# Constant set-up on the Pool queue of the attention phase: ordering of the mask fills and the count of the set-up semaphore

A Trainium2 kernel in raw Bass, reviewed for correctness before it was run.

## The reference

~~~python
import numpy as np
import jax
import jax.numpy as jnp
def _softmax(x, axis=-1):
    return jax.nn.softmax(x, axis=axis)
def _gelu(x):
    return jax.nn.gelu(x, approximate=True)
def _silu(x):
    return jax.nn.silu(x)
def _sigmoid(x):
    return jax.nn.sigmoid(x)
def _layernorm(x, axis=-1, eps=1e-05):
    m = jnp.mean(x, axis=axis, keepdims=True)
    v = jnp.var(x, axis=axis, keepdims=True)
    return (x - m) / jnp.sqrt(v + eps)
def _scatter_add(tgt, idx, src, axis=0):
    return tgt.at[idx].add(src)
def _segment_sum(src, seg, n):
    return jax.ops.segment_sum(src, seg, n)
kernel_name = 'mk_hybrid_d1_jaxref_r4_5007ac'
def setup_inputs(seed: int=0):
    np.random.seed(seed)
    _w = jnp.asarray
    def _L0_attn_a_setup():
        import jax, jax.numpy as jnp
        import numpy as np
        key = jax.random.key(seed)
        k1, k2 = jax.random.split(key, 2)
        B, T, C = (8, 512, 256)
        x = jax.random.normal(k1, (B, T, C), dtype=jnp.float32)
        W = jax.random.normal(k2, (C, C), dtype=jnp.float32) * (1.0 / np.sqrt(C))
        b = jnp.zeros((C,), dtype=jnp.float32)
        return {'x': x, 'W': W, 'b': b}
    _L0_attn_a_in = _L0_attn_a_setup()
    def _L0_attn_b_setup():
        import jax, jax.numpy as jnp
        import numpy as np
        B, S, HID = (2, 1024, 256)
        NH, HD, W = (16, 64, 128)
        ROPE_THETA = 10000.0
        def _apply_rope(x):
            s, d = (x.shape[2], x.shape[3])
            pos = jnp.arange(s, dtype=jnp.float32)
            inv_freq = 1.0 / ROPE_THETA ** (jnp.arange(0, d, 2, dtype=jnp.float32) / d)
            ang = pos[:, None] * inv_freq[None, :]
            cos = jnp.tile(jnp.cos(ang), (1, 2))[None, None]
            sin = jnp.tile(jnp.sin(ang), (1, 2))[None, None]
            x1, x2 = jnp.split(x, 2, axis=-1)
            rot = jnp.concatenate([-x2, x1], axis=-1)
            return x * cos + rot * sin
        key = jax.random.key(seed)
        ks = jax.random.split(key, 9)
        sc = 0.02
        return {'hidden_states': jax.random.normal(ks[0], (B, S, HID), dtype=jnp.float32), 'Wq': jax.random.normal(ks[1], (NH * HD, HID), dtype=jnp.float32) * sc, 'bq': jnp.zeros((NH * HD,), dtype=jnp.float32), 'Wk': jax.random.normal(ks[2], (NH * HD, HID), dtype=jnp.float32) * sc, 'bk': jnp.zeros((NH * HD,), dtype=jnp.float32), 'Wv': jax.random.normal(ks[3], (NH * HD, HID), dtype=jnp.float32) * sc, 'bv': jnp.zeros((NH * HD,), dtype=jnp.float32), 'Wo': jax.random.normal(ks[4], (HID, NH * HD), dtype=jnp.float32) * sc, 'bo': jnp.zeros((HID,), dtype=jnp.float32)}
    _L0_attn_b_in = _L0_attn_b_setup()
    def _L0_ffn_setup():
        import jax, jax.numpy as jnp
        import numpy as np
        DIM = 256
        def _reference_tuple_inner(x, W_r, W_k, W_v, mu_r, mu_k):
            B, T, C = x.shape
            x_prev = jnp.concatenate([jnp.zeros((B, 1, C), x.dtype), x[:, :-1, :]], axis=1)
            xr = mu_r * x + (1.0 - mu_r) * x_prev
            xk = mu_k * x + (1.0 - mu_k) * x_prev
            r = jax.nn.sigmoid(jnp.einsum('btc,dc->btd', xr, W_r))
            k = jnp.einsum('btc,dc->btd', xk, W_k)
            k_act = jnp.square(jax.nn.relu(k))
            out = r * jnp.einsum('btc,dc->btd', k_act, W_v)
            new_state = x[:, -1, :]
            return (out, new_state)
        key = jax.random.key(seed)
        ks = jax.random.split(key, 6)
        B, T, C = (8, 512, DIM)
        x = jax.random.normal(ks[0], (B, T, C), dtype=jnp.float32)
        s = 1.0 / np.sqrt(C)
        W_r = jax.random.uniform(ks[1], (C, C), jnp.float32, -s, s)
        W_k = jax.random.uniform(ks[2], (C, C), jnp.float32, -s, s)
        W_v = jax.random.uniform(ks[3], (C, C), jnp.float32, -s, s)
        mu_r = jax.random.uniform(ks[4], (C,), jnp.float32)
        mu_k = jax.random.uniform(ks[5], (C,), jnp.float32)
        return {'x': x, 'W_r': W_r, 'W_k': W_k, 'W_v': W_v, 'mu_r': mu_r, 'mu_k': mu_k}
    _L0_ffn_in = _L0_ffn_setup()
    _d = {'L0_attn_a_x': _L0_attn_a_in['x'], 'L0_attn_a_W': _L0_attn_a_in['W'], 'L0_attn_a_b': _L0_attn_a_in['b'], 'L0_attn_b_Wq': _L0_attn_b_in['Wq'], 'L0_attn_b_bq': _L0_attn_b_in['bq'], 'L0_attn_b_Wk': _L0_attn_b_in['Wk'], 'L0_attn_b_bk': _L0_attn_b_in['bk'], 'L0_attn_b_Wv': _L0_attn_b_in['Wv'], 'L0_attn_b_bv': _L0_attn_b_in['bv'], 'L0_attn_b_Wo': _L0_attn_b_in['Wo'], 'L0_attn_b_bo': _L0_attn_b_in['bo'], 'L0_ffn_W_r': _L0_ffn_in['W_r'], 'L0_ffn_W_k': _L0_ffn_in['W_k'], 'L0_ffn_W_v': _L0_ffn_in['W_v'], 'L0_ffn_mu_r': _L0_ffn_in['mu_r'], 'L0_ffn_mu_k': _L0_ffn_in['mu_k']}
    _x0 = _d['L0_attn_a_x']
    _d['L0_attn_a_x'] = jax.random.normal(jax.random.fold_in(jax.random.key(seed), 1), (4, 2048, 256), dtype=_x0.dtype)
    del _x0
    return _d
def reference(L0_attn_a_x, L0_attn_a_W, L0_attn_a_b, L0_attn_b_Wq, L0_attn_b_bq, L0_attn_b_Wk, L0_attn_b_bk, L0_attn_b_Wv, L0_attn_b_bv, L0_attn_b_Wo, L0_attn_b_bo, L0_ffn_W_r, L0_ffn_W_k, L0_ffn_W_v, L0_ffn_mu_r, L0_ffn_mu_k):
    def _L0_attn_a_ref(x, W, b):
        import jax, jax.numpy as jnp
        import numpy as np
        v = jnp.einsum('btc,dc->btd', x, W) + b
        B, T, C = x.shape
        y = jnp.broadcast_to(v[:, 1:2, :], (B, T, C))
        return y
    def _L0_attn_b_ref(hidden_states, Wq, bq, Wk, bk, Wv, bv, Wo, bo):
        import jax, jax.numpy as jnp
        import numpy as np
        B, S, HID = (2, 1024, 256)
        NH, HD, W = (16, 64, 128)
        ROPE_THETA = 10000.0
        def _apply_rope(x):
            s, d = (x.shape[2], x.shape[3])
            pos = jnp.arange(s, dtype=jnp.float32)
            inv_freq = 1.0 / ROPE_THETA ** (jnp.arange(0, d, 2, dtype=jnp.float32) / d)
            ang = pos[:, None] * inv_freq[None, :]
            cos = jnp.tile(jnp.cos(ang), (1, 2))[None, None]
            sin = jnp.tile(jnp.sin(ang), (1, 2))[None, None]
            x1, x2 = jnp.split(x, 2, axis=-1)
            rot = jnp.concatenate([-x2, x1], axis=-1)
            return x * cos + rot * sin
        b, s, _ = hidden_states.shape
        def proj(Wm, bm):
            y = hidden_states @ Wm.T + bm
            return y.reshape(b, s, NH, HD).transpose(0, 2, 1, 3)
        q = _apply_rope(proj(Wq, bq))
        k = _apply_rope(proj(Wk, bk))
        v = proj(Wv, bv)
        nb = s // W
        qb = q.reshape(b, NH, nb, W, HD)
        kb = k.reshape(b, NH, nb, W, HD)
        vb = v.reshape(b, NH, nb, W, HD)
        zpad = jnp.zeros_like(kb[:, :, :1])
        kcat = jnp.concatenate([jnp.concatenate([zpad, kb[:, :, :-1]], axis=2), kb], axis=3)
        vcat = jnp.concatenate([jnp.concatenate([zpad, vb[:, :, :-1]], axis=2), vb], axis=3)
        scale = 1.0 / jnp.sqrt(jnp.asarray(HD, dtype=q.dtype))
        scores = jnp.einsum('bhnqd,bhnkd->bhnqk', qb, kcat) * scale
        qi = jnp.arange(W)[:, None]
        kj = jnp.arange(2 * W)[None, :]
        band = (kj >= qi) & (kj <= qi + W)
        nidx = jnp.arange(nb)[:, None, None]
        valid = band[None] & ((nidx > 0) | (kj[None] >= W))
        scores = jnp.where(valid[None, None], scores, jnp.asarray(-1e+30, scores.dtype))
        attn = jax.nn.softmax(scores, axis=-1)
        ctx = jnp.einsum('bhnqk,bhnkd->bhnqd', attn, vcat)
        merged = ctx.reshape(b, NH, s, HD).transpose(0, 2, 1, 3).reshape(b, s, NH * HD)
        return merged @ Wo.T + bo
    def _L0_ffn_ref(x, W_r, W_k, W_v, mu_r, mu_k):
        import jax, jax.numpy as jnp
        import numpy as np
        DIM = 256
        def _reference_tuple_inner(x, W_r, W_k, W_v, mu_r, mu_k):
            B, T, C = x.shape
            x_prev = jnp.concatenate([jnp.zeros((B, 1, C), x.dtype), x[:, :-1, :]], axis=1)
            xr = mu_r * x + (1.0 - mu_r) * x_prev
            xk = mu_k * x + (1.0 - mu_k) * x_prev
            r = jax.nn.sigmoid(jnp.einsum('btc,dc->btd', xr, W_r))
            k = jnp.einsum('btc,dc->btd', xk, W_k)
            k_act = jnp.square(jax.nn.relu(k))
            out = r * jnp.einsum('btc,dc->btd', k_act, W_v)
            new_state = x[:, -1, :]
            return (out, new_state)
        return _reference_tuple_inner(x, W_r, W_k, W_v, mu_r, mu_k)[0]
    x = L0_attn_a_x
    x = x + _L0_attn_a_ref(_layernorm(x, axis=-1), L0_attn_a_W, L0_attn_a_b)
    x = x + _L0_ffn_ref(_layernorm(x, axis=-1), L0_ffn_W_r, L0_ffn_W_k, L0_ffn_W_v, L0_ffn_mu_r, L0_ffn_mu_k)
    x = x + _L0_attn_b_ref(_layernorm(x, axis=-1), L0_attn_b_Wq, L0_attn_b_bq, L0_attn_b_Wk, L0_attn_b_bk, L0_attn_b_Wv, L0_attn_b_bv, L0_attn_b_Wo, L0_attn_b_bo)
    x = x + _L0_ffn_ref(_layernorm(x, axis=-1), L0_ffn_W_r, L0_ffn_W_k, L0_ffn_W_v, L0_ffn_mu_r, L0_ffn_mu_k)
    return x
_drawn_inputs = setup_inputs
def setup_inputs(seed=0):
    import zlib
    import numpy as np
    out = dict(_drawn_inputs(seed))
    spreads = {'L0_attn_a_b': (0.0, 0.1),
     'L0_attn_b_bq': (0.0, 0.8),
     'L0_attn_b_bk': (0.0, 0.8),
     'L0_attn_b_bv': (0.0, 0.1),
     'L0_attn_b_bo': (0.0, 0.1)}
    factors = {'L0_attn_b_Wq': 8.0, 'L0_attn_b_Wk': 8.0, 'L0_ffn_mu_r': 5.47}
    for name, (base, spread) in spreads.items():
        noise = np.random.default_rng([zlib.crc32(name.encode()), seed]).standard_normal(out[name].shape)
        drawn = base * np.exp(spread * noise) if base else spread * noise
        out[name] = jnp.asarray(drawn.astype(out[name].dtype))
    for name, factor in factors.items():
        out[name] = (out[name] * factor).astype(out[name].dtype)
    return out
~~~

## The kernel before

This version failed with a data race:

~~~text
RaceCondition: Single-core race (core 0)
WRITE(at_masks) without proper synchronization with prior op WRITE(at_masks) which is Pool instruction #131, but this WRITE is only synchronized with Pool instructions through #128.
Prior Instruction I-3747 :  PL Memset out=[dt.float32@at_masks_set:[[512, 128], [1, 512]]] mode=Const constant=0 
Current Instruction I-3748 :  PL Memset out=[dt.float32@at_masks_set:[[512, 128], [1, 128]]] mode=Const constant=4048155338  update:S[at_made]++1
~~~

Parts that the change does not touch are left out, as marked.

~~~python
from contextlib import ExitStack
import concourse.bass as bass
import numpy as np
from concourse import mybir
F32 = mybir.dt.float32
F32R = mybir.dt.float32r
F16 = mybir.dt.float16
U32 = mybir.dt.uint32
ALU = mybir.AluOpType
ACT = mybir.ActivationFunctionType
AX = mybir.AxisListType
P = 128
BATCH, SEQ, C = 4, 2048, 256
NBLK = BATCH * SEQ // P
BPB = SEQ // P
CK = C // P
EPS = 1e-5
HEADS, HD = 16, 64
QKV = HEADS * HD
GROUP = 4
NG = HEADS // GROUP
SCALE = 1.0 / float(np.sqrt(HD))
MASKED = -1e30
W_TOP = 2.0**4
O_TOP = 2.0**10
S_LEAST = 2.0**-16
O_LEAST = 2.0**-60
BIAS_SHARE = 2.0**-8
EXPONENT = 0x7F800000
class Need:
    def __init__(self, eng):
        self.eng = eng
    def __call__(self, sem, count):
        if not isinstance(count, int) or count > 0:
            self.eng.wait_ge(sem, count)
def identity(nc, pool, tile, made, n=1):
    nc.gpsimd.memset(tile[:, :], 0.0).then_inc(made, 1)
    pool.wait_ge(made, n)
    nc.gpsimd.affine_select(out=tile[:, :], in_=tile[:, :], compare_op=ALU.not_equal, fill=1.0,
                            base=0, pattern=[[-1, P]], channel_multiplier=1).then_inc(made, 1)
def ffn_constants(nc, stack):
    def sb(what, shape, dt=F32):
        return stack.enter_context(nc.sbuf_tensor(f"ffn_{what}", shape, dt))
    return (sb("w_h", [P, 2, CK, C], F32R), sb("w_l", [P, 2, CK, C], F32R), sb("w_v", [P, CK, C]),
            sb("mu", [P, 2, CK]), sb("ident", [P, P]))
def ffn_phase(nc, sems, name, x_in, x_out, tiles, weights=None, value=None, side=None):
    CB = 4
    N = CB * P
    CHUNKS = NBLK // CB
    CPB = CHUNKS // BATCH
    SLOTS = 4
    R, K = 0, 1
    HIGH, LOW = 0, 1
    TERMS = ((HIGH, HIGH), (LOW, HIGH), (HIGH, LOW))
    def sem(what):
        return sems.enter_context(nc.semaphore(f"{name}_{what}"))
    with ExitStack() as mem:
        def sb(what, shape, dt=F32):
            return mem.enter_context(nc.sbuf_tensor(f"{name}_{what}", shape, dt))
        def bank(what):
            return mem.enter_context(nc.psum_tensor(f"{name}_{what}", [P, 2, 512], F32))
# ... lines 62 to 87 left out
        WR, WK = range(2)
# ... lines 89 to 191 left out
        def _(pool):
# ... lines 193 to 198 left out
            pool.wait_ge(ident_made, 2)
            def inverse_std(n, made):
                nc.gpsimd.tensor_tensor(veps[:, :], mv[:, :, 1], eps[:, :], ALU.add).then_inc(veps_made, 1)
                pool.wait_ge(veps_made, n)
                nc.gpsimd.tensor_tensor(rstd[:, :], veps[:, :], power[:, :], ALU.pow).then_inc(made, 1)
            first = 1 if value is not None else 0
            if value is not None:
# ... lines 206 to 266 left out
        def _(dve):
            need = Need(dve)
            def moments(src, n, made):
                for j in range(CB):
                    last = nc.vector.bn_stats(stats[:, j, :], src[:, j, :])
# ... lines 272 to 274 left out
                for j in range(CB):
                    last = nc.vector.bn_aggr(mv[:, j, :], stats[:, j, :])
                last.then_inc(made, 1)
            def shift_of(n):
                dve.wait_ge(rstd_made, n + 1)
# ... lines 280 to 508 left out
class Prepared:
    QN, KN, VN, ON = range(4)
    def __init__(self, nc, sems, held, wq_t, wk_t, wv_t, wo_t, bq, bk):
        def sb(what, shape, dt=F32):
            return held.enter_context(nc.sbuf_tensor(f"pre_{what}", shape, dt))
        def sem(what):
            return sems.enter_context(nc.semaphore(f"pre_{what}"))
# ... lines 516 to 529 left out
        self.w_up = sb("w_up", [P, 4])
        self.s_scale = sb("s_scale", [P, 1])
        self.o_down = sb("o_down", [P, 1])
        self.spill = nc.dram_tensor("w_max_of_partitions", (P, 4), F32, kind="Internal").ap()
        self.raw_in = sem("raw_in")
        self.w_maxed = sem("w_maxed")
        self.spilled = sem("spilled")
        self.all_in = sem("all_in")
        self.chain = sem("chain")
        self.w_upped = sem("w_upped")
        self.w_high = sem("w_high")
        self.w_low = sem("w_low")
    def sync_load(self, sp):
        for n, ap in enumerate(self.sources):
            sp.dma_start(self.raw[:, n, :].rearrange("p (k c) -> p k c", k=ap.shape[0] // P),
                         ap.rearrange("(k p) c -> p k c", p=P)).then_inc(self.raw_in, 16)
        for n, ap in enumerate(self.bias_sources):
            sp.dma_start(self.bias[:, n, :], ap).then_inc(self.raw_in, 16)
    def sync(self, sp, b, s):
        if b == 0 and s == 3:
            sp.wait_ge(self.w_maxed, 1)
            sp.dma_start(self.spill, self.w_max[:, :]).then_inc(self.spilled, 16)
        if b == BATCH - 1 and s == 0:
            sp.wait_ge(self.spilled, 16)
            sp.dma_start(self.w_all[:, :], self.spill.rearrange("p n -> (p n)").partition_broadcast(P))\
                .then_inc(self.all_in, 16)
    def target(self, n):
        if n == self.ON:
            return (self.wo_h[:, :, :].rearrange("p a c -> p (a c)"), self.wo_l[:, :, :].rearrange("p a c -> p (a c)"),
                    self.raw[:, n, :])
        cols = slice(n * QKV, (n + 1) * QKV)
        return (self.w_h[:, :, cols], self.w_l[:, :, cols], self.raw[:, n, :].rearrange("p (k c) -> p k c", k=CK))
    def vector(self, dve, b, s):
        nc = self.nc
        if b == 0 and s in (1, 2):
            dve.wait_ge(self.raw_in, 16 * 6)
            for n in (2 * s - 2, 2 * s - 1):
                nc.vector.tensor_reduce(self.w_max[:, n:n + 1], self.raw[:, n, :], AX.X, ALU.max,
                                        apply_absolute_value=True)
        if b == 0 and s == 3:
            nc.vector.tensor_reduce(self.b_max[:, :], self.bias[:, :, :], AX.X, ALU.max,
                                    apply_absolute_value=True).then_inc(self.chain, 1)
            dve.wait_ge(self.chain, 1)
            nc.vector.scalar_tensor_tensor(self.w_max[:, 0:2], self.b_max[:, :], BIAS_SHARE, self.w_max[:, 0:2],
                                           ALU.mult, ALU.max).then_inc(self.w_maxed, 1)
        if b == BATCH - 1 and s == 0:
            w_pow, w_up = self.w_pow, self.w_up
            dve.wait_ge(self.all_in, 16)
            nc.vector.tensor_reduce(self.w_top[:, :], self.w_all[:, :].rearrange("p (q n) -> p n q", n=4), AX.X,
                                    ALU.max).then_inc(self.chain, 1)
            dve.wait_ge(self.chain, 2)
            nc.vector.tensor_scalar(w_pow[:, :].bitcast(U32), self.w_top[:, :].bitcast(U32), EXPONENT, None,
                                    ALU.bitwise_and).then_inc(self.chain, 1)
            dve.wait_ge(self.chain, 3)
            nc.vector.tensor_scalar(w_pow[:, 0:2], w_pow[:, 0:2], S_LEAST, 1.0 / W_TOP, ALU.max, ALU.mult)
            nc.vector.tensor_scalar(w_pow[:, 2:3], w_pow[:, 2:3], O_LEAST, 1.0 / W_TOP, ALU.max, ALU.mult)
            nc.vector.tensor_scalar(w_pow[:, 3:4], w_pow[:, 3:4], O_LEAST, 1.0 / O_TOP, ALU.max,
                                    ALU.mult).then_inc(self.chain, 1)
            dve.wait_ge(self.chain, 4)
            nc.vector.reciprocal(w_up[:, :], w_pow[:, :]).then_inc(self.w_upped, 1)
            dve.wait_ge(self.w_upped, 1)
            nc.vector.tensor_scalar(self.bias[:, 0, :], self.bias[:, 0, :], w_up[:, 0:1], None, ALU.mult)
            nc.vector.tensor_scalar(self.bias[:, 1, :], self.bias[:, 1, :], w_up[:, 1:2], None, ALU.mult)
            nc.vector.scalar_tensor_tensor(self.s_scale[:, :], w_pow[:, 0:1], -SCALE, w_pow[:, 1:2], ALU.mult, ALU.mult)
            nc.vector.tensor_tensor(self.o_down[:, :], w_pow[:, 2:3], w_pow[:, 3:4], ALU.mult)
        if b == BATCH - 1:
            for n in ((), (0,), (1,), (2, 3))[s]:
                high, low, raw = self.target(n)
                dve.wait_ge(self.w_high, n + 1)
                nc.vector.scalar_tensor_tensor(low, raw, w_up_of(self, n), high, ALU.mult,
                                               ALU.subtract).then_inc(self.w_low, 1)
    def scalar(self, act, b, s):
        if b == BATCH - 1:
            for n in ((0,), (1,), (2,), (3,))[s]:
                high, low, raw = self.target(n)
                act.wait_ge(self.w_upped, 1)
                self.nc.scalar.activation(high, raw, ACT.Copy, scale=w_up_of(self, n)).then_inc(self.w_high, 1)
def w_up_of(prepared, n):
    return prepared.w_up[:, n:n + 1]
def attention_phase(nc, sems, x_in, x_out, pre, bv, bo, cos, sin):
    SB = 4
    NS = NBLK // SB
    SPB = SEQ // (SB * P)
    UNITS = NS * NG * SB
    STEPS = NS * NG
    ITER = 2 * NG * SB
    J = UNITS // ITER
    WCOLS = QKV // P
    VE = HD + 1
    HI, LO = 0, 1
    TERMS = ((HI, HI), (HI, LO), (LO, HI))
    QC, KC, VC = 0, QKV, 2 * QKV
    SLOTS = NG + 2 * SB
    HB = 4
    def sem(what):
        return sems.enter_context(nc.semaphore(f"at_{what}"))
    with ExitStack() as mem:
        def sb(what, shape, dt=F32):
            return mem.enter_context(nc.sbuf_tensor(f"at_{what}", shape, dt))
        def pb(what, shape):
            return mem.enter_context(nc.psum_tensor(f"at_{what}", shape, F32))
        w = (pre.w_h, pre.w_l)
        wo = (pre.wo_h, pre.wo_l)
        bias = pre.bias
        ct = pre.raw[:, :, :].rearrange("p a b -> p (a b)").bitcast(F16).rearrange(
            "p (r g e b a t) -> p r g e b a t", r=2, g=NG, e=2, b=SB, a=2)
        bv_cols = sb("bv_cols", [P, WCOLS])
        out_bias = sb("out_bias", [P, C])
        masks = sb("masks", [P, 2, 2 * P])
        mask_first = sb("mask_first", [P, 2 * P])
        tables = sb("tables", [P, 2, 2, SB * P])
        x_ln = sb("x_ln", [P, SB, C])
        stats = sb("stats", [P, SB, 6])
        mv = sb("mv", [P, SB, 2])
        veps = sb("veps", [P, SB])
        rstd = sb("rstd", [P, SB])
        shift = sb("shift", [P, SB])
        power = sb("power", [P, SB])
        eps = sb("eps", [P, SB])
        carrier = sb("carrier", [P, 2])
        pool_carrier = sb("pool_carrier", [P, 1])
        x_halves = sb("x_halves", [P, 2, SB, C], F16)
        xt = sb("xt", [P, 2, 2, SB, CK, P], F16)
        x_res = sb("x_res", [P, 2, C])
        k_first = sb("k_first", [P, SB * P])
        k_by = sb("k_by", [P, 4, SB * P])
        q_by = sb("q_by", [P, 4, SB * P])
        qt = sb("qt", [P, 2, 2, SB * P])
        kt = sb("kt", [P, 2, SLOTS, P])
        v_h = sb("v_h", [P, SLOTS, GROUP, VE], F16)
        v_l = sb("v_l", [P, SLOTS, GROUP, HD], F16)
        prob = sb("prob", [P, 2, GROUP, 2 * P])
        top = sb("top", [P, 2, GROUP])
        halves = sb("halves", [P, HB, 2, GROUP, 2 * P], F16)
        pt = sb("pt", [P, 2, 2, GROUP, 2, P], F16)
        inv = sb("inv", [P, GROUP, 1])
        ctx = sb("ctx", [P, 2, SB, GROUP * HD])
        c_halves = sb("c_halves", [P, 2, SB, GROUP * HD], F16)
        bv_wide = prob[:, 0, :, :].rearrange("p a (b c) -> p (a b) c", b=2)
        s_ps = pb("s_ps", [P, GROUP, 512])
        pr_ps = pb("pr_ps", [P, 2, 512])
        c_ps = pb("c_ps", [P, 512])
        o_ps = pb("o_ps", [P, 512])
        made = sem("made")
        const_in = sem("const_in")
        bv_made = sem("bv_made")
        ob_done = sem("ob_done")
        out_bias_made = sem("out_bias_made")
        mask_made = sem("mask_made")
        ln_in = sem("ln_in")
        tab_in = [sem("tab_in0"), sem("tab_in1")]
        res_in = [sem("res_in0"), sem("res_in1")]
        stored = [sem("stored0"), sem("stored1")]
        stats_made = sem("stats_made")
        mv_made = sem("mv_made")
        veps_made = sem("veps_made")
        rstd_made = sem("rstd_made")
        shift_made = sem("shift_made")
        xn_made = sem("xn_made")
        x_high = sem("x_high")
        x_low = sem("x_low")
        xt_in = [sem("xt_in0"), sem("xt_in1")]
        k_done = sem("k_done")
        q_done = sem("q_done")
        vp_done = sem("vp_done")
        k_copied = sem("k_copied")
        k_first_by = sem("k_first_by")
        k_second_by = sem("k_second_by")
        q_made = sem("q_made")
        k_roped = sem("k_roped")
        q_roped = sem("q_roped")
        k_carried = sem("k_carried")
        v_carried = sem("v_carried")
        v_high = sem("v_high")
        v_low = sem("v_low")
        s_done = sem("s_done")
        top_made = sem("top_made")
        p_made = sem("p_made")
        p_high = sem("p_high")
        p_low = sem("p_low")
        pt_in = [sem("pt_in0"), sem("pt_in1")]
        pv_done = sem("pv_done")
        inv_made = sem("inv_made")
        ctx_made = sem("ctx_made")
        ct_high = sem("ct_high")
        ct_low = sem("ct_low")
        ct_in = sem("ct_in")
        o_done = sem("o_done")
        res_biased = sem("res_biased")
        x_made = sem("x_made")
        MADE = 8
        block = mem.enter_context(nc.Block())
        def unit(j, m):
            return not isinstance(j, int) or 0 <= ITER * j + m < UNITS
        def step(j, q):
            return not isinstance(j, int) or 0 <= 8 * j + q < STEPS
        def big(j, s):
            return not isinstance(j, int) or 0 <= 2 * j + s < NS
        def over_units(slot):
            def run(eng):
                for j in (-1, 0):
                    for m in range(ITER):
                        slot(eng, j, m)
                with eng.Fori(1, J - 1) as j:
                    for m in range(ITER):
                        slot(eng, j, m)
                for m in range(ITER):
                    slot(eng, J - 1, m)
                for m in range(20):
                    slot(eng, J, m)
            return run
        def turned(j, m):
            return 16 * (ITER // 2 * j + m // 2 + 1)
        def xt_ready(j, s):
            return 16 * (j + s // 2 + 1)
        def tab_ready(j, s):
            return 32 * (j + s // 2 + 1)
        def own(q, b):
            return NG + SB * (q % 2) + b
        @block.sync
        def _(sp):
            need = Need(sp)
            sp.dma_start(bv_cols[:, :], bv).then_inc(const_in, 16)
            sp.dma_start(out_bias[:, :], bo.partition_broadcast(P)).then_inc(const_in, 16)
            def slot(j, m):
                q, b = divmod(m, 4)
                s, g = divmod(q, 4)
                n, t, S = ITER * j + m, 8 * j + q, 2 * j + s
                if g == 0 and b == 0 and big(j, s + 1):
                    sp.wait_ge(x_low, S + 2)
                    need(vp_done, 2 * NG * S)
                    sp.dma_start(xt[:, (s + 1) % 2, :, :, :, :].rearrange("p e b k t -> p (e b k) t"),
                                 x_halves[:, :, :, :].rearrange("p e b c -> p (e b c)"),
                                 transpose=True).then_inc(xt_in[(s + 1) % 2], 16)
                if g == 0 and b == 1 and big(j, s + 2):
                    need(x_low, S + 2)
                    sp.dma_start(x_ln[:, :, :], x_in[:, SB * (S + 2):SB * (S + 3), :]).then_inc(ln_in, 16)
                if g == 0 and b == 2 and big(j, s + 1):
                    need(q_made, 2 * NG * S)
                    need(k_second_by, NG * S)
                    need(k_first_by, 2 * NG * S)
                    at = SB * P * ((S + 1) % SPB)
                    for e, table in enumerate((cos, sin)):
                        sp.dma_start(tables[:, (s + 1) % 2, e, :],
                                     table[:, at:at + SB * P]).then_inc(tab_in[(s + 1) % 2], 16)
                if unit(j, m):
                    sp.wait_ge(p_low, n + 1)
                    need(pv_done, n - 1)
                    sp.dma_start(pt[:, m % 2, :, :, :, :].rearrange("p e h s t -> p (e h s) t"),
                                 halves[:, m % HB, :, :, :].rearrange("p e h k -> p (e h k)"),
                                 transpose=True).then_inc(pt_in[m % 2], 16)
                if b == 1 and step(j, q - 4):
                    i = t - 4
                    need(stored[i % 2], 16 * (i // 2))
                    sp.dma_start(x_res[:, i % 2, :], x_in[:, i, :]).then_inc(res_in[i % 2], 16)
                if b == 2 and step(j, q - 5):
                    i = t - 5
                    sp.wait_ge(x_made, i + 1)
                    sp.dma_start(x_out[:, i, :], x_res[:, i % 2, :]).then_inc(stored[i % 2], 16)
                if b == 2 and step(j, q - 1):
                    sp.wait_ge(ct_low, t)
                    need(o_done, SB * ((t - 1) // NG - 1))
                    sp.dma_start(ct[:, (q - 1) // 4 % 2, (q - 1) % 4, :, :, :, :].rearrange("p e b a t -> p (e b a) t"),
                                 c_halves[:, :, :, :].rearrange("p e b c -> p (e b c)"),
                                 transpose=True).then_inc(ct_in, 16)
            for j in range(-1, J):
                for m in range(ITER):
                    slot(j, m)
            for m in range(20):
                slot(J, m)
            for r in range(2):
                sp.wait_ge(stored[r], 16 * NBLK // 2)
        @block.gpsimd
        def _(pool):
            need = Need(pool)
            nc.gpsimd.memset(power[:, :], -0.5)
            nc.gpsimd.memset(eps[:, :], EPS).then_inc(made, 1)
            nc.gpsimd.memset(masks[:, :, :], 0.0)
            nc.gpsimd.memset(masks[:, 0, 0:P], MASKED).then_inc(made, 1)
            pool.wait_ge(made, 2)
            past = dict(compare_op=ALU.is_ge, fill=MASKED, base=0, pattern=[[1, P]], channel_multiplier=-1)
            until = dict(compare_op=ALU.is_ge, fill=MASKED, base=0, pattern=[[-1, P]], channel_multiplier=1)
            for kind, half, rule in ((0, 1, until), (1, 0, past), (1, 1, until)):
                part = masks[:, kind, half * P:(half + 1) * P]
                nc.gpsimd.affine_select(out=part, in_=part, **rule).then_inc(made, 1)
            nc.gpsimd.memset(kt[:, :, 0:NG, :], 0.0).then_inc(made, 1)
            nc.gpsimd.memset(v_h[:, 0:NG, :, 0:HD], 0.0)
            nc.gpsimd.memset(v_h[:, :, :, HD:VE], 1.0).then_inc(made, 1)
            nc.gpsimd.memset(v_l[:, 0:NG, :, :], 0.0).then_inc(made, 1)
            def carry(sem_, count, own_sem, own_count):
                pool.wait_ge(own_sem, own_count)
                nc.gpsimd.tensor_tensor(pool_carrier[:, :], eps[:, 0:1], eps[:, 0:1], ALU.add)
                pool.wait_ge(sem_, count)
                nc.gpsimd.tensor_tensor(pool_carrier[:, :], eps[:, 0:1], eps[:, 0:1], ALU.add)
            def slot(pool, j, m):
                q, b = divmod(m, 4)
                s, g = divmod(q, 4)
                t, S = 8 * j + q, 2 * j + s
                if b == 0 and step(j, q + 1):
                    par = (q + 1) % 2
                    for half, op in enumerate((ALU.subtract, ALU.add)):
                        pool.wait_ge(q_made, 2 * (t + 1) + half + 1)
                        need(s_done, 2 * (t + 1) - 2)
                        nc.gpsimd.tensor_tensor(qt[:, par, half, :], q_by[:, 2 * half, :], q_by[:, 2 * half + 1, :],
                                                op).then_inc(q_roped, 1)
                if b == 0 and step(j, q - 5):
                    pool.wait_ge(res_in[(q - 5) % 2], 16 * (4 * j + (q - 5) // 2 + 1))
                    pool.wait_ge(out_bias_made, 1)
                    nc.gpsimd.tensor_tensor(x_res[:, (q - 5) % 2, :], x_res[:, (q - 5) % 2, :], out_bias[:, :],
                                            ALU.add).then_inc(res_biased, 1)
                if b == 0 and g == 3 and big(j, s + 2):
                    pool.wait_ge(mv_made, 2 * (S + 3))
                    need(xn_made, S + 2)
                    nc.gpsimd.tensor_tensor(veps[:, :], mv[:, :, 1], eps[:, :], ALU.add).then_inc(veps_made, 1)
                    pool.wait_ge(veps_made, S + 3)
                    nc.gpsimd.tensor_tensor(rstd[:, :], veps[:, :], power[:, :], ALU.pow).then_inc(rstd_made, 1)
                if b == 1 and step(j, q):
                    carry(s_done, 2 * t + 1, k_roped, 2 * (t + 1))
                    nc.gpsimd.tensor_copy(kt[:, :, g, :], kt[:, :, own(q, SB - 1), :]).then_inc(k_carried, 1)
                if b == 3 and step(j, q):
                    carry(pv_done, 4 * t + 1, v_low, 2 * (t + 1))
                    nc.gpsimd.tensor_copy(v_h[:, g, :, :], v_h[:, own(q, SB - 1), :, :])
                    nc.gpsimd.tensor_copy(v_l[:, g, :, :], v_l[:, own(q, SB - 1), :, :]).then_inc(v_carried, 1)
                if b == 3 and step(j, q + 2):
                    r = (q + 2) // 4 % 2
                    pool.wait_ge(tab_in[r], tab_ready(j, (q + 2) // 4))
                    pool.wait_ge(k_copied, t + 3)
                    need(k_roped, 2 * (t + 2))
                    nc.gpsimd.tensor_tensor(k_by[:, 0, :], k_first[:, :], tables[:, r, 0, :], ALU.mult)\
                        .then_inc(k_first_by, 1)
                    nc.gpsimd.tensor_tensor(k_by[:, 3, :], k_first[:, :], tables[:, r, 1, :], ALU.mult)\
                        .then_inc(k_first_by, 1)
                    pool.wait_ge(k_first_by, 2 * (t + 3))
                    pool.wait_ge(k_second_by, t + 3)
                    need(s_done, 2 * (t + 2) - 2)
                    for half, op in enumerate((ALU.subtract, ALU.add)):
                        nc.gpsimd.tensor_tensor(kt[:, half, own(q, 0):own(q, 0) + SB, :].rearrange("p s t -> p (s t)"),
                                                k_by[:, 2 * half, :], k_by[:, 2 * half + 1, :],
                                                op).then_inc(k_roped, 1)
            over_units(slot)(pool)
        @block.vector
        def _(dve):
            need = Need(dve)
            nc.vector.memset(carrier[:, :], 0.0)
            dve.wait_ge(const_in, 32)
            nc.vector.tensor_copy(bv_wide[:, :, :], bv_cols[:, :].unsqueeze(2).broadcast_to([P, WCOLS, P]))\
                .then_inc(bv_made, 1)
            dve.wait_ge(ob_done, 1)
            nc.vector.tensor_tensor(out_bias[:, :], c_ps[:, 0:C], out_bias[:, :], ALU.add).then_inc(out_bias_made, 1)
            dve.wait_ge(made, MADE)
            def tops(j, m):
                dve.wait_ge(s_done, ITER // 2 * j + m // 2 + 1)
                need(p_made, ITER * j + m - 1)
                nc.vector.memset(carrier[:, 0:1], 0.0)
                mask = mask_first[:, :] if m % 16 == 0 and m // 16 % 2 == 0 else masks[:, 1, :]
                for h in range(GROUP):
                    last = nc.vector.tensor_tensor_reduce(
                        out=prob[:, m % 2, h, :], in0=s_ps[:, h, m % 2 * 2 * P:(m % 2 + 1) * 2 * P], in1=mask,
                        scale=pre.s_scale[:, :], scalar=3e38, op0=ALU.add, op1=ALU.min,
                        accum_out=top[:, m % 2, h:h + 1])
                last.then_inc(top_made, 1)
            def p_low_of(j, m):
                dve.wait_ge(p_high, ITER * j + m + 1)
                nc.vector.tensor_tensor(halves[:, m % HB, 1, :, :], prob[:, m % 2, :, :], halves[:, m % HB, 0, :, :],
                                        ALU.subtract).then_inc(p_low, 1)
            def context(j, m):
                q, b = divmod(m, 4)
                dve.wait_ge(pv_done, ITER * j + m + 1)
                src = c_ps[:, 0:GROUP * VE].rearrange("p (h d) -> p h d", d=VE)
                nc.vector.reciprocal(inv[:, :, :], src[:, :, HD:VE]).then_inc(inv_made, 1)
                dve.wait_ge(inv_made, ITER * j + m + 1)
                need(ct_low, 8 * j + q - 1)
                nc.vector.tensor_tensor(ctx[:, q % 2, b, :].rearrange("p (h d) -> p h d", d=HD),
                                        src[:, :, 0:HD], inv[:, :, :].broadcast_to([P, GROUP, HD]),
                                        ALU.mult).then_inc(ctx_made, 1)
            def moments(j, s, part):
                S = 2 * j + s
                dve.wait_ge(ln_in, 16 * (S + 1))
                nc.vector.memset(carrier[:, 1:2], 0.0)
                for blk in (2 * part, 2 * part + 1):
                    last = nc.vector.bn_stats(stats[:, blk, :], x_ln[:, blk, :])
                last.then_inc(stats_made, 1)
                dve.wait_ge(stats_made, 2 * S + part + 1)
                need(rstd_made, S)
                nc.vector.memset(carrier[:, 1:2], 0.0)
                for blk in (2 * part, 2 * part + 1):
                    last = nc.vector.bn_aggr(mv[:, blk, :], stats[:, blk, :])
                last.then_inc(mv_made, 1)
            def rotated(out, src, bias_at, table, made_):
                return nc.vector.scalar_tensor_tensor(out, src, bias_at, table, ALU.add, ALU.mult)
            def slot(dve, j, m):
                q, b = divmod(m, 4)
                s, g = divmod(q, 4)
                t, S = 8 * j + q, 2 * j + s
                if unit(j, m + 1):
                    tops(j, m + 1)
                if unit(j, m):
                    p_low_of(j, m)
                if unit(j, m - 2):
                    context(j, m - 2)
                if b == 0 and g >= 2 and big(j, s + 2):
                    moments(j, s + 2, g - 2)
                if b == 0 and g == 0 and big(j, s + 1):
                    dve.wait_ge(x_high, S + 2)
                    nc.vector.tensor_tensor(x_halves[:, 1, :, :], x_ln[:, :, :], x_halves[:, 0, :, :],
                                            ALU.subtract).then_inc(x_low, 1)
                if b == 1 and g == 3 and big(j, s + 2):
                    dve.wait_ge(rstd_made, S + 3)
                    need(xn_made, S + 2)
                    nc.vector.scalar_tensor_tensor(shift[:, :], mv[:, :, 0], -1.0, rstd[:, :], ALU.mult,
                                                   ALU.mult).then_inc(shift_made, 1)
                if b == 1 and step(j, q - 5):
                    i, r = t - 5, (q - 5) % 2
                    dve.wait_ge(o_done, i + 1)
                    dve.wait_ge(res_biased, i + 1)
                    nc.vector.scalar_tensor_tensor(x_res[:, r, :], o_ps[:, 0:C], pre.o_down[:, :], x_res[:, r, :],
                                                   ALU.mult, ALU.add).then_inc(x_made, 1)
                if b == 1 and step(j, q + 1):
                    for half in range(2):
                        dve.wait_ge(v_high, 2 * (t + 1) + half + 1)
                        at = own(q + 1, 2 * half)
                        nc.vector.tensor_tensor(v_l[:, at:at + 2, :, :],
                                                pr_ps[:, half, :].rearrange("p (b h d) -> p b h d", b=2, d=HD),
                                                v_h[:, at:at + 2, :, 0:HD], ALU.subtract).then_inc(v_low, 1)
                if b == 2 and step(j, q - 1):
                    dve.wait_ge(ct_high, t)
                    nc.vector.tensor_tensor(c_halves[:, 1, :, :], ctx[:, (q - 1) % 2, :, :], c_halves[:, 0, :, :],
                                            ALU.subtract).then_inc(ct_low, 1)
                if b >= 2 and step(j, q + 2):
                    r, gg = (q + 2) // 4 % 2, (q + 2) % 4
                    cosines, sines = tables[:, r, 0, :], tables[:, r, 1, :]
                    dve.wait_ge(tab_in[r], tab_ready(j, (q + 2) // 4))
                    nc.vector.memset(carrier[:, 1:2], 0.0)
                    if b == 2:
                        dve.wait_ge(k_done, 2 * (t + 3))
                        need(k_roped, 2 * (t + 2))
                        second = bias[:, 1, 2 * gg + 1:2 * gg + 2]
                        nc.vector.scalar_tensor_tensor(k_by[:, 1, :], pr_ps[:, 1, :], second, sines, ALU.add, ALU.mult)
                        nc.vector.scalar_tensor_tensor(k_by[:, 2, :], pr_ps[:, 1, :], second, cosines, ALU.add,
                                                       ALU.mult).then_inc(k_second_by, 1)
                    else:
                        dve.wait_ge(q_done, 2 * (t + 3))
                        need(q_roped, 2 * (t + 2))
                        for at, half, table in ((0, 0, cosines), (1, 1, sines), (2, 1, cosines), (3, 0, sines)):
                            col = bias[:, 0, 2 * gg + half:2 * gg + half + 1]
                            last = nc.vector.scalar_tensor_tensor(q_by[:, at, :], pr_ps[:, half, :], col, table,
                                                                  ALU.add, ALU.mult)
                            if at % 2 == 1:
                                last.then_inc(q_made, 1)
                if m == ITER - 2 and (not isinstance(j, int) or j + 1 < J):
                    kind = (j + 1) % 2
                    nc.vector.tensor_copy(mask_first[:, :], masks[:, kind, :]).then_inc(mask_made, 1)
                    dve.wait_ge(mask_made, j + 2)
                    nc.vector.memset(carrier[:, 0:1], 0.0)
            over_units(slot)(dve)
        @block.scalar
        def _(act):
            need = Need(act)
            def slot(act, j, m):
                q, b = divmod(m, 4)
                s, g = divmod(q, 4)
                t, S = 8 * j + q, 2 * j + s
                if unit(j, m + 1):
                    n, u = ITER * j + m + 1, m + 1
                    act.wait_ge(top_made, n + 1)
                    for h in range(GROUP):
                        last = nc.scalar.activation(prob[:, u % 2, h, :], prob[:, u % 2, h, :], ACT.Exp,
                                                    bias=top[:, u % 2, h:h + 1], scale=-1.0)
                    last.then_inc(p_made, 1)
                    act.wait_ge(p_made, n + 1)
# ... lines 1000 to 1033 left out
        def _(pe):
# ... lines 1035 to 1039 left out
            last.then_inc(ob_done, 1)
            pe.wait_ge(made, MADE)
            pe.wait_ge(out_bias_made, 1)
            def project(r, col, done):
# ... lines 1044 to 1130 left out
def build(nc, x, wa_t, ba, wq_t, bq, wk_t, bk, wv_t, bv, wo_t, bo, wr_t, wkk_t, wvv_t, mu_r, mu_k, cos, sin, out):
    x1 = nc.dram_tensor("x_after_ffn", (P, NBLK, C), F32, kind="Internal").ap()
    x2 = nc.dram_tensor("x_after_attention", (P, NBLK, C), F32, kind="Internal").ap()
# ... lines 1134 to 1141 left out
def rope_tables():
    freq = (1.0 / np.power(np.float32(10000.0), np.arange(0, HD, 2, dtype=np.float32) / np.float32(HD))).astype(np.float32)
    angle = np.arange(SEQ, dtype=np.float32)[:, None] * freq[None, :]
    lay = lambda a: np.ascontiguousarray(np.tile(a.astype(np.float32).T, (GROUP, 1)))
# ... lines 1146 to 1148 left out
def kernel(**inputs):
# ... lines 1150 to 1168 left out
    args = [nc.dram_tensor(f"in_{n}", v.shape, _mybir.dt.from_np(v.dtype), kind="ExternalInput").ap()
            for n, v in arrays.items()]
    out = nc.dram_tensor("out_x", (P, NBLK, C), _mybir.dt.float32, kind="ExternalOutput").ap()
# ... lines 1172 to 1176 left out
~~~

## The change

The attention phase builds its band masks on the Pool engine: it clears both mask kinds, fills the previous-block half of the first-block kind with the masked value, and cuts the triangular edges with affine selects. The change gives the clearing memset its own increment of `made` and waits for it before the overlapping fill, so that every later write to `masks` follows the clear. The total that the vector and tensor engines wait for, `MADE`, rises from 8 to 9 to match.

~~~diff
--- before.py
+++ after.py
@@ -716,9 +716,9 @@
         ct_in = sem("ct_in")
         o_done = sem("o_done")
         res_biased = sem("res_biased")
         x_made = sem("x_made")
-        MADE = 8
+        MADE = 9
         block = mem.enter_context(nc.Block())
         def unit(j, m):
             return not isinstance(j, int) or 0 <= ITER * j + m < UNITS
         def step(j, q):
@@ -803,11 +803,11 @@
         def _(pool):
             need = Need(pool)
             nc.gpsimd.memset(power[:, :], -0.5)
             nc.gpsimd.memset(eps[:, :], EPS).then_inc(made, 1)
-            nc.gpsimd.memset(masks[:, :, :], 0.0)
+            nc.gpsimd.memset(masks[:, :, :], 0.0).then_inc(made, 1)
+            pool.wait_ge(made, 2)
             nc.gpsimd.memset(masks[:, 0, 0:P], MASKED).then_inc(made, 1)
-            pool.wait_ge(made, 2)
             past = dict(compare_op=ALU.is_ge, fill=MASKED, base=0, pattern=[[1, P]], channel_multiplier=-1)
             until = dict(compare_op=ALU.is_ge, fill=MASKED, base=0, pattern=[[-1, P]], channel_multiplier=1)
             for kind, half, rule in ((0, 1, until), (1, 0, past), (1, 1, until)):
                 part = masks[:, kind, half * P:(half + 1) * P]
~~~

## The check

The check is the build for the chip, then a run in the instruction-level simulator with its race detector on. The run must end, and the outputs must be finite and agree with the reference within bounds. The ways it can end:

A. it passes
B. a data race: two accesses to the same memory (SBUF, PSUM or DRAM) that nothing orders, a PSUM bank conflict among them
C. a semaphore race: a wait that different increments can meet, or an increment or clear that is not ordered with a wait and can change what the wait sees
D. deadlock or hang: instructions wait on each other for ever, whether the build finds the cycle, the simulator stops, or the run times out
E. NaN or inf turns up in an output or on the way
F. wrong values: finite, but they differ from the reference by more than the check allows
G. a read of memory that was never written or still holds another tile's data, or an access out of bounds
H. the build refuses the kernel: no space, an operand or instruction that the hardware rules do not allow, or a check of the builder such as low-precision accumulation
I. the chip stops the program with an error

## The review, before the run

**The changed lines.** Increments of `made` are now: eps 1, clear of `masks` 2, MASKED fill 3, three affine selects 4 to 6, `kt` 7, second `v_h` memset 8, `v_l` 9. `MADE = 9` agrees. `pool.wait_ge(made, 2)` needs both the eps memset and the clear, because the fill that gives 3 comes after the wait. The reported write-after-write is therefore closed. The selects touch `[0, P:2P]`, `[1, 0:P]` and `[1, P:2P]`. They overlap the clear, which is waited for, but not the MASKED fill. The two `v_h` memsets write disjoint columns (`0:HD` and `HD:VE`). DVE reads `masks` only after `dve.wait_ge(made, MADE)`.

**Buffers checked and found ordered.**
- `prob`: `tops` for unit n waits for `p_made` n-1. The preceding `p_low_of` has already waited for the ACT copy that reads the same half.
- `halves`, four deep: by the time unit n is written, `context` has waited for `pv_done` of unit n-4. That wait implies the transposing DMA has read the older entry.
- `pt_in[m % 2]`: the DMA for unit n waits for `pv_done` n-1, so only one DMA per semaphore is in flight.
- `k_by`, `q_by`, `qt`: each rewrite waits on `k_roped`, `q_roped` or `s_done` of the earlier use.
- `mask_first`: DVE waits on its own `mask_made`, j+2, before the next reader. The copies at j = -1 to 6 give counts 1 to 8, which match.

**Doubtful: the carriers.** `carry` writes `pool_carrier` twice with only a PE wait between the writes. DVE writes `carrier[:, 1:2]` in `moments` part 0 and again in part 1, with only `ln_in` between. These are same-engine writes with no completion wait between them, the same class as the reported fault. The patterns here are identical, whereas the reported pair differed in size (512 against 128). Whether the detector accepts identical patterns cannot be settled from the code.

**Least trusted: which units get the first-block mask.** The line is `mask = mask_first[:, :] if m % 16 == 0 and m // 16 % 2 == 0 else masks[:, 1, :]`.

With `q, b = divmod(m, 4)` and `s, g = divmod(q, 4)`, the block b is innermost and the head group g comes next. `context` confirms it by writing `ctx[:, q % 2, b, :]`. Pool confirms it by carrying the last block's keys into `kt[:, :, g, :]` for each group.

A batch has SPB = 4 super-blocks, so its first block is s = 0, b = 0, j even, for every g. Those are units m = 0, 4, 8 and 12. The condition holds only for m = 0, reached as `tops(j, 32)` of the previous j. Units 4, 8 and 12 take `masks[:, 1, :]`, which admits previous-block keys with kj >= qi.

The reference masks all kj < W when nidx is 0. In the kernel, 12 of 16 heads therefore see the wrong keys in the first 128 rows of each of the 4 batches:
- Batch 0 sees zero keys with score 0. The ones column of `v_h` adds their weight to the denominator: 128 spurious keys in row 0.
- Batches 1 to 3 attend to the last block of the preceding batch, because no batch boundary in the code shown clears slot g.

Everything is finite. Values are about 0.02·16 = 0.32, and the output projection gives about 32·0.02·0.32 = 0.2. The error is therefore of order 0.1 to 0.2 in early rows of 512 of 8192, on outputs of order 1. The three-term f16 splitting elsewhere aims far below that.

**Numerics otherwise.** The negated `s_scale` with a running min gives the row maximum. -1e30 scaled stays finite, and the diagonal key is always kept, so no NaN is expected.

**Deadlock and build.** All visible waits on `made` use 2 or `MADE`. The earlier version already built, and no shape changed.

Chances: A 6%, B 26%, C 2%, D 4%, E 2%, F 55%, G 3%, H 1%, I 1%.

Forecast: F

## The result

The version failed with a data race.

~~~text
RaceCondition: Single-core race (core 0)
WRITE(at_carrier) without proper synchronization with prior op WRITE(at_carrier) which is DVE instruction #333, but this WRITE is only synchronized with DVE instructions through #332.
Prior Instruction I-4693 : DVE Memset wait:S[at_stats_made]>=1 out=[dt.float32@at_carrier_set+1:[[2, 128], [1, 1]]] mode=Const constant=0 
Current Instruction I-4697 : DVE Memset wait:S[at_ln_in]>=16 out=[dt.float32@at_carrier_set+1:[[2, 128], [1, 1]]] mode=Const constant=0 
~~~

## The repair

A later version passed the same check. Against the failing version:

~~~diff
--- before.py
+++ after.py
@@ -640,20 +640,20 @@
         tables = sb("tables", [P, 2, 2, SB * P])
         x_ln = sb("x_ln", [P, SB, C])
         stats = sb("stats", [P, SB, 6])
         mv = sb("mv", [P, SB, 2])
         veps = sb("veps", [P, SB])
         rstd = sb("rstd", [P, SB])
         shift = sb("shift", [P, SB])
         power = sb("power", [P, SB])
         eps = sb("eps", [P, SB])
-        carrier = sb("carrier", [P, 2])
-        pool_carrier = sb("pool_carrier", [P, 1])
+        carrier = sb("carrier", [P, 3])
+        pool_carrier = sb("pool_carrier", [P, 2])
         x_halves = sb("x_halves", [P, 2, SB, C], F16)
         xt = sb("xt", [P, 2, 2, SB, CK, P], F16)
         x_res = sb("x_res", [P, 2, C])
         k_first = sb("k_first", [P, SB * P])
         k_by = sb("k_by", [P, 4, SB * P])
         q_by = sb("q_by", [P, 4, SB * P])
         qt = sb("qt", [P, 2, 2, SB * P])
         kt = sb("kt", [P, 2, SLOTS, P])
         v_h = sb("v_h", [P, SLOTS, GROUP, VE], F16)
@@ -810,23 +810,22 @@
             past = dict(compare_op=ALU.is_ge, fill=MASKED, base=0, pattern=[[1, P]], channel_multiplier=-1)
             until = dict(compare_op=ALU.is_ge, fill=MASKED, base=0, pattern=[[-1, P]], channel_multiplier=1)
             for kind, half, rule in ((0, 1, until), (1, 0, past), (1, 1, until)):
                 part = masks[:, kind, half * P:(half + 1) * P]
                 nc.gpsimd.affine_select(out=part, in_=part, **rule).then_inc(made, 1)
             nc.gpsimd.memset(kt[:, :, 0:NG, :], 0.0).then_inc(made, 1)
             nc.gpsimd.memset(v_h[:, 0:NG, :, 0:HD], 0.0)
             nc.gpsimd.memset(v_h[:, :, :, HD:VE], 1.0).then_inc(made, 1)
             nc.gpsimd.memset(v_l[:, 0:NG, :, :], 0.0).then_inc(made, 1)
-            def carry(sem_, count, own_sem, own_count):
-                pool.wait_ge(own_sem, own_count)
-                nc.gpsimd.tensor_tensor(pool_carrier[:, :], eps[:, 0:1], eps[:, 0:1], ALU.add)
+            def carry(n, carried, before, sem_, count):
+                need(carried, before)
                 pool.wait_ge(sem_, count)
-                nc.gpsimd.tensor_tensor(pool_carrier[:, :], eps[:, 0:1], eps[:, 0:1], ALU.add)
+                nc.gpsimd.tensor_tensor(pool_carrier[:, n:n + 1], eps[:, 0:1], eps[:, 0:1], ALU.add)
             def slot(pool, j, m):
                 q, b = divmod(m, 4)
                 s, g = divmod(q, 4)
                 t, S = 8 * j + q, 2 * j + s
                 if b == 0 and step(j, q + 1):
                     par = (q + 1) % 2
                     for half, op in enumerate((ALU.subtract, ALU.add)):
                         pool.wait_ge(q_made, 2 * (t + 1) + half + 1)
                         need(s_done, 2 * (t + 1) - 2)
@@ -838,22 +837,22 @@
                     nc.gpsimd.tensor_tensor(x_res[:, (q - 5) % 2, :], x_res[:, (q - 5) % 2, :], out_bias[:, :],
                                             ALU.add).then_inc(res_biased, 1)
                 if b == 0 and g == 3 and big(j, s + 2):
                     pool.wait_ge(mv_made, 2 * (S + 3))
                     need(xn_made, S + 2)
                     nc.gpsimd.tensor_tensor(veps[:, :], mv[:, :, 1], eps[:, :], ALU.add).then_inc(veps_made, 1)
                     pool.wait_ge(veps_made, S + 3)
                     nc.gpsimd.tensor_tensor(rstd[:, :], veps[:, :], power[:, :], ALU.pow).then_inc(rstd_made, 1)
                 if b == 1 and step(j, q):
-                    carry(s_done, 2 * t + 1, k_roped, 2 * (t + 1))
+                    carry(0, k_carried, t, s_done, 2 * t + 1)
                     nc.gpsimd.tensor_copy(kt[:, :, g, :], kt[:, :, own(q, SB - 1), :]).then_inc(k_carried, 1)
                 if b == 3 and step(j, q):
-                    carry(pv_done, 4 * t + 1, v_low, 2 * (t + 1))
+                    carry(1, v_carried, t, pv_done, 4 * t + 1)
                     nc.gpsimd.tensor_copy(v_h[:, g, :, :], v_h[:, own(q, SB - 1), :, :])
                     nc.gpsimd.tensor_copy(v_l[:, g, :, :], v_l[:, own(q, SB - 1), :, :]).then_inc(v_carried, 1)
                 if b == 3 and step(j, q + 2):
                     r = (q + 2) // 4 % 2
                     pool.wait_ge(tab_in[r], tab_ready(j, (q + 2) // 4))
                     pool.wait_ge(k_copied, t + 3)
                     need(k_roped, 2 * (t + 2))
                     nc.gpsimd.tensor_tensor(k_by[:, 0, :], k_first[:, :], tables[:, r, 0, :], ALU.mult)\
                         .then_inc(k_first_by, 1)
@@ -864,30 +863,29 @@
                     need(s_done, 2 * (t + 2) - 2)
                     for half, op in enumerate((ALU.subtract, ALU.add)):
                         nc.gpsimd.tensor_tensor(kt[:, half, own(q, 0):own(q, 0) + SB, :].rearrange("p s t -> p (s t)"),
                                                 k_by[:, 2 * half, :], k_by[:, 2 * half + 1, :],
                                                 op).then_inc(k_roped, 1)
             over_units(slot)(pool)
         @block.vector
         def _(dve):
             need = Need(dve)
-            nc.vector.memset(carrier[:, :], 0.0)
             dve.wait_ge(const_in, 32)
             nc.vector.tensor_copy(bv_wide[:, :, :], bv_cols[:, :].unsqueeze(2).broadcast_to([P, WCOLS, P]))\
                 .then_inc(bv_made, 1)
             dve.wait_ge(ob_done, 1)
             nc.vector.tensor_tensor(out_bias[:, :], c_ps[:, 0:C], out_bias[:, :], ALU.add).then_inc(out_bias_made, 1)
             dve.wait_ge(made, MADE)
             def tops(j, m):
                 dve.wait_ge(s_done, ITER // 2 * j + m // 2 + 1)
-                need(p_made, ITER * j + m - 1)
-                nc.vector.memset(carrier[:, 0:1], 0.0)
-                mask = mask_first[:, :] if m % 16 == 0 and m // 16 % 2 == 0 else masks[:, 1, :]
+                need(p_low, ITER * j + m - 1)
+                nc.vector.memset(carrier[:, m % 2:m % 2 + 1], 0.0)
+                mask = mask_first[:, :] if m % SB == 0 and m // 16 % 2 == 0 else masks[:, 1, :]
                 for h in range(GROUP):
                     last = nc.vector.tensor_tensor_reduce(
                         out=prob[:, m % 2, h, :], in0=s_ps[:, h, m % 2 * 2 * P:(m % 2 + 1) * 2 * P], in1=mask,
                         scale=pre.s_scale[:, :], scalar=3e38, op0=ALU.add, op1=ALU.min,
                         accum_out=top[:, m % 2, h:h + 1])
                 last.then_inc(top_made, 1)
             def p_low_of(j, m):
                 dve.wait_ge(p_high, ITER * j + m + 1)
                 nc.vector.tensor_tensor(halves[:, m % HB, 1, :, :], prob[:, m % 2, :, :], halves[:, m % HB, 0, :, :],
@@ -899,25 +897,24 @@
                 nc.vector.reciprocal(inv[:, :, :], src[:, :, HD:VE]).then_inc(inv_made, 1)
                 dve.wait_ge(inv_made, ITER * j + m + 1)
                 need(ct_low, 8 * j + q - 1)
                 nc.vector.tensor_tensor(ctx[:, q % 2, b, :].rearrange("p (h d) -> p h d", d=HD),
                                         src[:, :, 0:HD], inv[:, :, :].broadcast_to([P, GROUP, HD]),
                                         ALU.mult).then_inc(ctx_made, 1)
             def moments(j, s, part):
                 S = 2 * j + s
                 dve.wait_ge(ln_in, 16 * (S + 1))
-                nc.vector.memset(carrier[:, 1:2], 0.0)
                 for blk in (2 * part, 2 * part + 1):
                     last = nc.vector.bn_stats(stats[:, blk, :], x_ln[:, blk, :])
                 last.then_inc(stats_made, 1)
                 dve.wait_ge(stats_made, 2 * S + part + 1)
                 need(rstd_made, S)
-                nc.vector.memset(carrier[:, 1:2], 0.0)
+                nc.vector.memset(carrier[:, 2:3], 0.0)
                 for blk in (2 * part, 2 * part + 1):
                     last = nc.vector.bn_aggr(mv[:, blk, :], stats[:, blk, :])
                 last.then_inc(mv_made, 1)
             def rotated(out, src, bias_at, table, made_):
                 return nc.vector.scalar_tensor_tensor(out, src, bias_at, table, ALU.add, ALU.mult)
             def slot(dve, j, m):
                 q, b = divmod(m, 4)
                 s, g = divmod(q, 4)
                 t, S = 8 * j + q, 2 * j + s
@@ -953,19 +950,18 @@
                                                 v_h[:, at:at + 2, :, 0:HD], ALU.subtract).then_inc(v_low, 1)
                 if b == 2 and step(j, q - 1):
                     dve.wait_ge(ct_high, t)
                     nc.vector.tensor_tensor(c_halves[:, 1, :, :], ctx[:, (q - 1) % 2, :, :], c_halves[:, 0, :, :],
                                             ALU.subtract).then_inc(ct_low, 1)
                 if b >= 2 and step(j, q + 2):
                     r, gg = (q + 2) // 4 % 2, (q + 2) % 4
                     cosines, sines = tables[:, r, 0, :], tables[:, r, 1, :]
                     dve.wait_ge(tab_in[r], tab_ready(j, (q + 2) // 4))
-                    nc.vector.memset(carrier[:, 1:2], 0.0)
                     if b == 2:
                         dve.wait_ge(k_done, 2 * (t + 3))
                         need(k_roped, 2 * (t + 2))
                         second = bias[:, 1, 2 * gg + 1:2 * gg + 2]
                         nc.vector.scalar_tensor_tensor(k_by[:, 1, :], pr_ps[:, 1, :], second, sines, ALU.add, ALU.mult)
                         nc.vector.scalar_tensor_tensor(k_by[:, 2, :], pr_ps[:, 1, :], second, cosines, ALU.add,
                                                        ALU.mult).then_inc(k_second_by, 1)
                     else:
                         dve.wait_ge(q_done, 2 * (t + 3))
@@ -974,19 +970,18 @@
                             col = bias[:, 0, 2 * gg + half:2 * gg + half + 1]
                             last = nc.vector.scalar_tensor_tensor(q_by[:, at, :], pr_ps[:, half, :], col, table,
                                                                   ALU.add, ALU.mult)
                             if at % 2 == 1:
                                 last.then_inc(q_made, 1)
                 if m == ITER - 2 and (not isinstance(j, int) or j + 1 < J):
                     kind = (j + 1) % 2
                     nc.vector.tensor_copy(mask_first[:, :], masks[:, kind, :]).then_inc(mask_made, 1)
                     dve.wait_ge(mask_made, j + 2)
-                    nc.vector.memset(carrier[:, 0:1], 0.0)
             over_units(slot)(dve)
         @block.scalar
         def _(act):
             need = Need(act)
             def slot(act, j, m):
                 q, b = divmod(m, 4)
                 s, g = divmod(q, 4)
                 t, S = 8 * j + q, 2 * j + s
                 if unit(j, m + 1):
~~~

## Which parts matter

Each of these was run through the same check:

- the repair without its part at lines 873 to 873 (from `nc.vector.memset(carrier[:, :], 0.0)`) of the failing version: passed the check
- the repair without its part at lines 914 to 914 (from `nc.vector.memset(carrier[:, 1:2], 0.0)`) of the failing version: passed the check
- only the part of the repair at lines 649 to 650 (from `carrier = sb("carrier", [P, 2])`) of the failing version: was refused by the build ("AssertionError: tensor_tensor free size mismatch: AP[0] has 2 elements per partition, AP[1] has 1 elements per partition /   line 869, in _: over_units(slot)(pool) /   line 732, in run: slot(eng, j, m)")
- only the part of the repair at lines 819 to 850 (from `def carry(sem_, count, own_sem, own_count):`) of the failing version: was refused by the build ("IndexError: slice (Some(1), Some(2), None) for dimension 1 is out of range [0, 1] for [128, 1] /   line 868, in _: over_units(slot)(pool) /   line 732, in run: slot(eng, j, m)")
- only the part of the repair at lines 914 to 914 (from `nc.vector.memset(carrier[:, 1:2], 0.0)`) of the failing version: was refused by the build ("IndexError: slice (Some(2), Some(3), None) for dimension 1 is out of range [0, 2] for [128, 2] /   line 984, in _: over_units(slot)(dve) /   line 732, in run: slot(eng, j, m)")
- the repair without its part at lines 649 to 650 (from `carrier = sb("carrier", [P, 2])`) of the failing version: was refused by the build ("IndexError: slice (Some(1), Some(2), None) for dimension 1 is out of range [0, 1] for [128, 1] /   line 868, in _: over_units(slot)(pool) /   line 732, in run: slot(eng, j, m)")

## Why

The fault is a pair of unordered DVE writes to one scratch column. `moments` contains `nc.vector.memset(carrier[:, 1:2], 0.0)` twice: once after the `ln_in` wait, and once after the `stats_made` wait. It is called for part 0 and then for part 1 of each super-block.

The message fixes the trip. `wait:S[at_stats_made]>=1` is `2 * S + part + 1` with S = 0 and part = 0, so the prior write is the second memset of part 0. `wait:S[at_ln_in]>=16` is `16 * (S + 1)` with S = 0. The current write is the first memset of part 1. Both lie in the prologue at j = -1: g = 2, b = 0 is m = 8, and g = 3, b = 0 is m = 12. In that range the conditions of every other DVE branch are false, so only the two `bn_aggr` of part 0 stand between the writes.

On DVE the order is as follows:

1. Part 0: memset, then two `bn_stats`, the last with `.then_inc(stats_made, 1)`.
2. `dve.wait_ge(stats_made, 1)`, then the second memset, which is #333. The wait covers work through the `bn_stats` just before it, #332.
3. Two `bn_aggr`, the last with `.then_inc(mv_made, 1)`. DVE does not wait on `mv_made`.
4. Part 1: the wait on `ln_in`, a DMA semaphore, then the first memset.

Step 4 adds no knowledge of #333, hence "only synchronized with DVE instructions through #332". Identical patterns and identical values did not excuse the pair.

The previous fault on `masks` was another write-after-write on one engine. It is not what stops this version: the `carrier` memsets stand unchanged in the earlier version, so the change did not cause this failure. The later version keeps that change (`MADE = 9` and the moved wait) and passes.

In the repair, deleting the first memset of `moments` removes the current instruction of the message. The memset that remains stands after `dve.wait_ge(stats_made, 2 * S + part + 1)`. In part 1 that wait covers part 1's own `bn_stats`, which follow part 0's memset in DVE order, so part 0's memset is covered too. This removes the unordered access rather than hiding it, though the access carried no data.

The runs settle some parts. With line 914 left at `carrier[:, 1:2]` the repair still passes, so the move to column 2 is not needed. With the initial `memset(carrier[:, :], 0.0)` kept it still passes, so deleting that is not needed either. Without the widened tiles the build refuses, because `carry` then slices column 1 of a one-column `pool_carrier`. Each of the three parts run alone was also refused, so those runs say nothing about the race.

Other edits treat the same class by the code. The memsets at the rotations and after `mask_made` go. `tops` alternates columns behind `need(p_low, ITER * j + m - 1)`. `carry` writes once, in its own column, after `need(carried, before)`. No run isolates any of these. Deleting only the first memset of `moments` would end the reported pair, but whether the next carrier write would then be reported was not run.

The edit from `m % 16 == 0` to `m % SB == 0` has nothing to do with this race. It changes which units get the first-block mask, and no run isolates it.

## On a chip

For the reported pair only the checker objects: both memsets write 0.0 to the same column, and no line shown reads `carrier`, so either order leaves the same bytes. This rests on the code. The rule behind the check is real, since the Trainium skill's page "VectorE: DVE Perf Modes" reports stale data between consecutive DVE operations with no semaphore, but that measurement is of reads after writes.

## The review in hindsight

The review named the cause and chose another letter. It wrote "DVE writes `carrier[:, 1:2]` in `moments` part 0 and again in part 1, with only `ln_in` between", which is the reported pair, and gave B 26%.

The step that went wrong is "Whether the detector accepts identical patterns cannot be settled from the code." It assumed that the shape of the access might matter. The earlier message states its ground in instruction numbers: the write "is only synchronized with Pool instructions through #128". Applied to DVE, that test needs a wait that covers the earlier memset. `mv_made`, the only DVE increment between the two memsets, is never waited on by DVE.

The order of failures raises the weight of that one doubt. The forecast rests on wrong values, yet the carrier pair lies in the prologue, before any output could be compared. If the detector objects to the pair, the race comes first.

No run confirmed or refuted the mask argument. The repair does change exactly that line, to `m % SB == 0`, but no run tests it apart.

The entry for `prob` also counted only the ACT side. DVE's own read in `p_low_of` before the rewrite in `tops` was not examined. The repair turns that wait into `p_low`, and no run isolates it.

## What to carry to other kernels

After a race report on one engine's repeated writes, search every engine for other buffers written twice, including scratch whose contents look irrelevant. For each pair on one of DVE, Pool and ACT, find an explicit drain of that engine between the two writes, or a wait, direct or through another engine, on a semaphore raised by the earlier write or by a later instruction of the same engine that its datapath executes (an increment on a nop can fire before earlier work completes), and check that the count cannot be met without that increment; a wait on a DMA does not serve unless that DMA itself depends on the write. In the race shown, the same address, pattern and value did not exempt the pair. When both a race and wrong values are suspected, ask which the run reaches first.
